# A change to a kernel

A Trainium2 kernel in raw Bass. Each change is traced through the code before it is run; then its result is given, and at the end why.

## The inputs

The reference program's inputs, by name, type and shape:

~~~text
L0_attn_x: float32 [4, 1024, 256]
L0_attn_Wq: float32 [256, 256]
L0_attn_Wk: float32 [256, 256]
L0_attn_Wv: float32 [256, 256]
L0_attn_Wf1: float32 [256, 32]
L0_attn_Wf2: float32 [32, 256]
L0_attn_Wbeta: float32 [256, 8]
L0_attn_Wog1: float32 [256, 32]
L0_attn_Wog2: float32 [32, 256]
L0_attn_norm_w: float32 [256]
L0_attn_Wo: float32 [256, 256]
L0_ffn_w1: float32 [8, 1024, 256]
L0_ffn_w2: float32 [8, 256, 512]
L0_ffn_router_w: float32 [8, 256]
~~~

## The kernel

This version passes the check below. Parts that the changes do not touch are left out, as marked.

~~~python
import numpy as np
from contextlib import ExitStack
from dataclasses import dataclass
import concourse.bass as bass
from concourse import mybir
F32 = mybir.dt.float32
I32 = mybir.dt.int32
U32 = mybir.dt.uint32
ALU = mybir.AluOpType
ACT = mybir.ActivationFunctionType
AX = mybir.AxisListType
P = 128
BATCH, SEQ, DIM = 4, 1024, 256
TOKENS = BATCH * SEQ
KCH = DIM // P
EXPERTS, INNER, TOPK = 8, 512, 2
TILES = TOKENS // P
ICH = INNER // P
LN_EPS = 1e-5
SLOTS = TOKENS * TOPK // P + EXPERTS - 1
PAIRS = SLOTS // 2
# ... lines 22 to 28 stand in the diff
XW = DIM + 4
# ... lines 30 to 37 stand in the diff
RANK = 32
EPS = 1e-6
CT = 16
SUB = 2 * CT
UN = 16
PT = CT * UN
PASSES = SEQ // PT
# ... lines 45 to 47 left out
LOW, PAIR = 3, 2
# ... lines 49 to 54 left out
def clear(nc, sems):
# ... lines 56 to 59 left out
    with nc.Block() as block:
        @block.sync
        def _(sp):
# ... lines 63 to 65 left out
        def _(act):
# ... lines 67 to 69 left out
        def _(dve):
# ... lines 71 to 90 left out
    link(dve.scalar_tensor_tensor(out=tmp[:, :], in0=tmp[:, :], scalar=-0.5, in1=var[:, :], op0=ALU.mult, op1=ALU.mult))
    link(dve.scalar_tensor_tensor(out=root[:, :], in0=tmp[:, :], scalar=1.5, in1=root[:, :], op0=ALU.add, op1=ALU.mult))
class Counting:
    def __init__(self, lasting, s_own):
        self.ones, self.row, self.s_own, self.links = lasting["ones"], lasting["row"], s_own, 0
        k = 64
        self.LT = self.row[:, 0:k]
        self.EXPERT, self.FIRST = (self.row[:, k + EXPERTS * i:k + EXPERTS * (i + 1)] for i in range(2))
        k += 2 * EXPERTS
        self.STEPS, self.COUNT = self.row[:, k:k + TOKENS // P], self.row[:, k + TOKENS // P:]
    def link(self, dve, ins):
        self.links += 1
        ins.then_inc(self.s_own, 1)
        dve.wait_ge(self.s_own, self.links)
class Routing(Counting):
    def __init__(self, table, lasting, sb, sem, banks, rw, ident, rows, slot_u):
        super().__init__(lasting, sem("r_own"))
        self.rw, self.ident, self.lower = rw, ident, lasting["lower"]
        self.next, self.token = table.next, table.token
        self.rows, self.slot_u = rows, slot_u
        self.stats, self.xt = sb("stats", [P, GT, 6]), [sb(f"xt{i}", [P, KCH, P]) for i in range(2)]
# ... lines 112 to 118 left out
        self.p_t, self.p_g, self.p_c = banks
        (self.s_stat, self.s_var, self.s_ln, self.s_std, self.s_xn, self.s_tr, self.s_xt, self.s_gate, self.s_sub, self.s_exp,
         self.s_both, self.s_cnt, self.s_rows) = (
            sem("r_" + n) for n in "stat var ln std xn tr xt gate sub exp both cnt rows".split())
# ... lines 123 to 127 left out
    def load(sp, lasting, cst, s_cst):
        for n in ("lower", "ones", "row", "part"):
            sp.dma_start(lasting[n][:, :], cst[n]).then_inc(s_cst, 16)
# ... lines 131 to 134 left out
    def stats_vector(self, dve, x, i):
        dve.bn_stats(self.stats[:, i, :], x[:, i, :]).then_inc(self.s_stat, 1)
    def moments_vector(self, dve, g):
        r = self
        def link(ins):
            r.link(dve, ins)
        dve.wait_ge(r.s_stat, GT * (g + 1))
        dve.tensor_tensor(r.mean[:, :], r.stats[:, :, 1], r.stats[:, :, 4], ALU.add)
        dve.tensor_tensor(r.dm[:, :], r.stats[:, :, 1], r.stats[:, :, 4], ALU.subtract)
        link(dve.tensor_tensor(r.var[:, :], r.stats[:, :, 2], r.stats[:, :, 5], ALU.add))
        dve.tensor_tensor(r.dm[:, :], r.dm[:, :], r.dm[:, :], ALU.mult)
        dve.tensor_scalar(r.mean[:, :], r.mean[:, :], 0.5, None, ALU.mult)
        link(dve.tensor_scalar(r.var[:, :], r.var[:, :], 1.0 / DIM, LN_EPS, ALU.mult, ALU.add))
        dve.scalar_tensor_tensor(out=r.var[:, :], in0=r.dm[:, :], scalar=0.25, in1=r.var[:, :],
                                 op0=ALU.mult, op1=ALU.add).then_inc(r.s_var, 1)
# ... lines 150 to 158 left out
    def row_vector(self, dve, g, x, i):
        r, b = self, g % len(self.rows)
        dve.tensor_scalar(r.rows[b][:, i, 0:DIM], x[:, i, :], r.mean[:, i:i + 1], r.rstd[:, i:i + 1],
                          ALU.subtract, ALU.mult).then_inc(r.s_xn, 1)
    def logits_vector(self, dve, g):
        r = self
        logits = r.p_g[g].rearrange("p (i e) -> p i e", e=EXPERTS)
# ... lines 166 to 181 left out
        def link(ins):
            r.link(dve, ins)
# ... lines 184 to 190 left out
        def link(ins):
            r.link(dve, ins)
# ... lines 193 to 204 left out
        def link(ins):
            r.link(dve, ins)
# ... lines 207 to 216 left out
        def link(ins):
            r.link(dve, ins)
# ... lines 219 to 228 left out
        def link(ins):
            r.link(dve, ins)
        dve.wait_ge(r.s_cnt, 2 * (g + 1))
        before = r.p_c[g][0].rearrange("p (i e) -> p i e", e=EXPERTS)
# ... lines 233 to 240 left out
    def place_vector(self, dve, g):
        r, b = self, g % len(self.rows)
        def link(ins):
            r.link(dve, ins)
# ... lines 245 to 247 left out
        dve.tensor_copy(r.slot_u[b][:, :, :], r.slot_f[:, :, :]).then_inc(r.s_rows, 1)
    def std_scalar(self, act, g):
        act.wait_ge(self.s_var, g + 1)
        act.activation(self.rstd[:, :], self.var[:, :], ACT.Ln).then_inc(self.s_ln, 1)
        act.wait_ge(self.s_ln, g + 1)
        act.activation(self.rstd[:, :], self.rstd[:, :], ACT.Exp, scale=-0.5).then_inc(self.s_std, 1)
# ... lines 254 to 286 left out
    def late_turn_tensor(self, pe, g, q):
        r, b, n = self, g % len(self.rows), GT * g + 2 * q
        pe.wait_ge(r.s_xn, n + 2)
        pe.wait_ge(r.s_xt, n)
        for i in range(2):
            for k in range(KCH):
                t = pe.transpose(r.late[:, i * DIM + k * P:i * DIM + (k + 1) * P], r.rows[b][:, 2 * q + i, k * P:(k + 1) * P], r.ident[:, :])
            t.then_inc(r.s_tr, 1)
    def late_turn_scalar(self, act, g, q):
        r, n = self, GT * g + 2 * q
        act.wait_ge(r.s_tr, n + 2)
        act.wait_ge(r.s_gate, n)
        for i in range(2):
            act.copy(r.xt[i][:, :, :].rearrange("p k t -> p (k t)"), r.late[:, i * DIM:(i + 1) * DIM]).then_inc(r.s_xt, 1)
    def late_gate_tensor(self, pe, g, q):
        r, n = self, GT * g + 2 * q
        pe.wait_ge(r.s_xt, n + 2)
        for i in range(2):
            for k in range(KCH):
                t = pe.matmul(r.p_g[g][:, (2 * q + i) * EXPERTS:(2 * q + i + 1) * EXPERTS], r.xt[i][:, k, :], r.rw[:, k, :], start=(k == 0), stop=(k == KCH - 1))
            t.then_inc(r.s_gate, 1)
    def count_tensor(self, pe, g):
        r = self
        pe.wait_ge(r.s_both, g + 1)
        if g > 0:
            pe.wait_ge(r.s_rows, g)
        flat = r.both[:, :, :].rearrange("p i e -> p (i e)")
        pe.matmul(r.p_c[g][0], r.lower[:, :], flat, start=True, stop=True).then_inc(r.s_cnt, 1)
        pe.matmul(r.p_c[g][1], r.ones[:, :], flat, start=True, stop=True).then_inc(r.s_cnt, 1)
def scatter(pool, rows, slot_u, xs, s_scat, tiles=range(GT)):
    for i in tiles:
# ... lines 318 to 324 stand in the diff
        self.next, self.token, self.used = sb("next", [P, EXPERTS]), sb("token", [P, GT]), sb("used", [P, EXPERTS + 1])
        self.s_tab, self.s_tail = sem("t_tab"), sem("t_tail")
    def room(self, sb, sem):
        self.need = sb("need", [P, EXPERTS, TOKENS // P])
        self.cnt, self.ntile, self.tend, self.free, self.step = (sb(n, [P, EXPERTS]) for n in ("cnt", "ntile", "tend", "free", "step"))
        self.done, self.tile_f = sb("done", [P, SLOTS, EXPERTS]), sb("tile_f", [P, SLOTS])
        self.s_zero = sem("t_zero")
    def empty(self, pool, rows, part):
        pool.memset(rows[:, :], 0.0).then_inc(self.s_zero, 1)
        pool.wait_ge(self.s_zero, 1)
        pool.tensor_scalar(rows[:, DIM:DIM + 1], part, float(TOKENS), None, ALU.add)
        pool.memset(rows[:, XW - 1:XW], -1.0).then_inc(self.s_zero, 1)
# ... lines 337 to 344 left out
    def entries_vector(self, dve, link, r, a, b):
        t = self
        big, count, done = [P, b - a, EXPERTS], r.COUNT[:, a:b], t.done[:, a:b, :]
        link(dve.tensor_tensor(done, count.unsqueeze(2).to_broadcast(big), t.tend[:, :].unsqueeze(1).to_broadcast(big), ALU.is_ge))
        link(dve.tensor_reduce(t.tab_f[:, a:b], done, AX.X, ALU.add))
        dve.tensor_scalar(t.tab_f[:, a:b], t.tab_f[:, a:b], float(EXPERTS - 1), None, ALU.min)
        link(dve.tensor_tensor(done, done, t.free[:, :].unsqueeze(1).to_broadcast(big), ALU.mult))
        link(dve.tensor_reduce(t.tile_f[:, a:b], done, AX.X, ALU.add))
        link(dve.tensor_tensor(t.tile_f[:, a:b], t.tile_f[:, a:b], count, ALU.add))
    def full_vector(self, dve, r):
        t = self
        def link(ins):
            r.link(dve, ins)
        t.count_vector(dve, link, r, P - 1)
        link(dve.tensor_tensor_scan(t.tend[:, :], r.ones[:, 0:EXPERTS], t.ntile[:, :], 0.0, ALU.mult, ALU.add))
# ... lines 360 to 370 stand in the diff
            r.link(dve, ins)
# ... lines 372 to 378 stand in the diff
    def rest_entries_vector(self, dve, r):
# ... lines 380 to 390 stand in the diff
            sp.wait_ge(self.s_tail, 1)
        row = sp.value_load(self.tail[0:1, e:e + 1], min_val=0, max_val=XS_SPARE - P)
        sp.dma_start(xs[bass.ds(row, P), :], empty[:, :]).then_inc(s, 16)
def spare_rows(eng, empty, xs, s):
    for m in range(SPARE_TILES):
        eng.dma_start(xs[XS_SPARE + m * P:XS_SPARE + (m + 1) * P, :], empty[:, :]).then_inc(s, 16)
def ffn_first(nc, tag, x_in, x1, a, xs, pool_sems):
    with ExitStack() as ctx:
        sems = []
        def sb(name, shape, dt=F32):
            return ctx.enter_context(nc.sbuf_tensor(f"{tag}_{name}", shape, dt))
        def sem(name):
            sems.append(ctx.enter_context(nc.semaphore(f"{tag}_{name}")))
            return sems[-1]
# ... lines 405 to 419 stand in the diff
            for g in range(GROUPS):
                for b in range(BATCH):
                    sp.dma_start(x[g][:, 2 * b:2 * b + 2, :], x_in[b * SEQ + g * PT:b * SEQ + (g + 1) * PT, :].rearrange("(i p) d -> p i d", p=P)).then_inc(s_x[g], 16)
                if g == 0:
                    sp.dma_start(ident[:, :], a["ident"]).then_inc(s_cst, 16)
                    sp.dma_start(rw[:, :, :], a["rwt"]).then_inc(s_cst, 16)
                    Routing.load(sp, lasting, a, s_cst)
            for g in range(GROUPS):
                sp.wait_ge(s_x[g], 16 * BATCH)
                for b in range(BATCH):
# ... lines 430 to 469 stand in the diff
            for g in range(LEAD):
# ... lines 471 to 479 stand in the diff
        sems = []
        def sb(name, shape, dt=F32):
            return ctx.enter_context(nc.sbuf_tensor(f"{tag}_{name}", shape, dt))
        def sem(name):
            sems.append(ctx.enter_context(nc.semaphore(f"{tag}_{name}")))
            return sems[-1]
        psum = [ctx.enter_context(nc.psum_tensor(f"{tag}_bank{i}", [P, 512], F32)) for i in range(8)]
        ident, rw, s_copy = sb("ident", [P, P]), sb("rw", [P, KCH, EXPERTS]), sem("copy")
        s_id, s_cst, s_x, s_init = sem("id"), sem("cst"), sem("x"), sem("init")
        x, empty = sb("x", [P, GT, DIM]), sb("empty", [P, XW])
        lasting = Routing.lasting(sb, a)
        table.room(sb, sem)
        r = Routing(table, lasting, sb, sem, (psum[0:2], [late_gate(psum)], [late_counts(psum)]), rw, ident,
                    [sb("rows", [P, GT, XW])], [sb("slot_u", [P, TOPK, GT], U32)])
        def first_sync(sp):
            wts.load(sp, a, range(1))
            sp.dma_start(ident[:, :], a["ident"]).then_inc(s_id, 16)
        def next_sync(sp, load):
            sp.wait_ge(wts.s, 32)
# ... lines 499 to 505 stand in the diff
            for m in range(AHEAD, AHEAD + 2):
                load(m, m % 2)
        def first_scalar(act):
            act.preload_act_table_set("silu_and_others")
        def first_tensor(pe):
            pe.wait_ge(s_id, 16)
        def first_gpsimd(pool):
            pool.wait_ge(s_cst, 16 * 5)
            table.empty(pool, empty, lasting["part"][:, 0:1])
            pool.wait_ge(s_x, 16 * BATCH)
        def copy_out(sp):
            for g in range(GROUPS):
                rows = slice(g * TOKENS // GROUPS, (g + 1) * TOKENS // GROUPS)
                sp.dma_start(out[rows, :].rearrange("(p i) d -> p (i d)", p=P),
                             x2[rows, :].rearrange("(p i) d -> p (i d)", p=P)).then_inc(s_copy, 16)
# ... lines 521 to 528 stand in the diff
def late_counts(psum):
    return psum[7][:, P:P + GT * EXPERTS], psum[7][:, 2 * P:2 * P + GT * EXPERTS]
@dataclass
class Front:
    sync: object
    next_sync: object
    vector: object
    scalar: object
    tensor: object
    gpsimd: object
@dataclass
class Late:
    r: object
    g: int
    x: object
    s_x: object
    s_cst: object
    constants: int
    s_init: object
# ... lines 548 to 553 stand in the diff
        self.s = sem("w")
    def load(self, sp, a, which):
        for e in which:
            if e > 0:
                sp.wait_ge(self.s, 32 * e)
            sp.dma_start(self.w1[:, e * 2048:(e + 1) * 2048].rearrange("p (k f) -> p k f", k=KCH), a["w1t"][e]).then_inc(self.s, 16)
# ... lines 560 to 572 stand in the diff
    place = [sb(f"place{i}", [P, 1], U32) for i in range(2)]
    first, weight, place_f = ([sb(f"{n}{i}", [P, 1]) for i in range(2)] for n in ("first", "weight", "place_f"))
    s_out = [pool_sems["out0"], pool_sems["out1"]]
    w1, w2 = wts.w1, wts.w2
# ... lines 577 to 583 stand in the diff
    s_g, s_u, s_silu, s_act = sem("g"), sem("u"), sem("silu"), sem("act")
    s_now = [sem("gate_now"), sem("up_now")]
    s_y, s_ys, s_go = sem("y"), sem("ys"), sem("go")
# ... lines 587 to 593 stand in the diff
        else:
            eng.wait_ge(s_in[b], 16 * j + (16 - 8 * ahead))
    def fetch(eng, copy, m, b, half):
        e = eng.value_load(table.expert[0:1, bass.ds(m, 1)], min_val=0, max_val=EXPERTS - 1)
        eng.wait_ge(wts.s, e * 32 + 32)
        src = w1[:, :].rearrange("p (e k s f) -> p e k s f", e=EXPERTS, k=KCH, s=2)[:, bass.ds(e, 1), :, half, :]
        copy(half_now[half][b][:, :, :], src.rearrange("p e k f -> p (e k) f")).then_inc(s_now[half], 1)
    with nc.Block() as block:
        @block.sync
        def _(sp):
            def load(m, b):
                if not early(m, ahead):
# ... lines 606 to 612 stand in the diff
            for b in range(2):
# ... lines 614 to 629 stand in the diff
            if finish is not None:
                for b in range(2):
                    sp.wait_ge(s_out[b], 16 * (PAIRS + 1 - b))
                finish(sp)
        @block.tensor
        def _(pe):
# ... lines 636 to 664 left out
            def expert(m):
                return pe.value_load(table.expert[0:1, bass.ds(m, 1)], min_val=0, max_val=EXPERTS - 1)
            def step(j, b, last=False):
                m = 2 * j + b
                lead = isinstance(m, int) and m == 0
                if not last:
                    turn_rows(m + 1, j + (b == 1), 1 - b)
                up(m, b, 0)
                up(m, b, 1)
# ... lines 674 to 700 stand in the diff
            down(SLOTS - 1, 0, expert(SLOTS - 1))
# ... lines 702 to 714 stand in the diff
            def step(m, b, last=False):
                act.wait_ge(s_xT, m + 1)
                if not early(m):
                    act.wait_ge(s_u, m - 1)
                act.copy(rowsT[b][:, :], p_x).then_inc(s_xTs, 1)
                if isinstance(m, int):
                    route(m)
                act.wait_ge(s_g, m + 1)
                if not early(m):
                    act.wait_ge(s_y, m - 1)
                act.activation(inner[b][:, :], p_g[b][:, :], ACT.Silu).then_inc(s_silu, 1)
                if not last:
                    fetch(act, act.copy, m + 1, 1 - b, 0)
# ... lines 728 to 740 stand in the diff
        @block.vector
        def _(dve):
            def meta(m, j, b):
                arrived(dve, m, j, b)
                row = tile(m, b)
                if not early(m):
                    dve.wait_ge(s_ys, m - 1)
                dve.tensor_tensor(first[b][:, :], row[:, DIM + 3:DIM + 4], table.tab_f[:, bass.ds(m, 1)], ALU.is_equal).then_inc(s_first, 1)
# ... lines 749 to 760 left out
            def step(m, j, b, last=False):
                dve.wait_ge(s_silu, m + 1)
                dve.wait_ge(s_u, m + 1)
                dve.tensor_tensor(inner[b][:, :], inner[b][:, :], p_u[b][:, :], ALU.mult).then_inc(s_act, 1)
                if not last:
                    fetch(dve, dve.tensor_copy, m + 1, 1 - b, 1)
                if not (isinstance(m, int) and m == 0):
                    weigh(m - 1, j if b == 1 else j - 1, 1 - b)
# ... lines 769 to 815 stand in the diff
            weigh(SLOTS - 1, PAIRS, 0)
        @block.gpsimd
        def _(pool):
            def step(m, j, b):
                pool.wait_ge(s_ys, m + 1)
                if not (isinstance(m, int) and m == 0):
                    pool.wait_ge(s_out[1 - b], 16 * j if b == 0 else 16 * j + 16)
# ... lines 823 to 836 stand in the diff
            for b in range(2):
                pool.wait_ge(s_out[b], 16 * (PAIRS + 1 - b))
def attn_constants():
# ... lines 840 to 852 left out
def attn(nc, x1, x2, xs, w, f_scr, table, pool_sems):
    cst = w
    with ExitStack() as ctx:
        def last(name, shape, dt=F32):
            return ctx.enter_context(nc.sbuf_tensor(f"at_{name}", shape, dt))
        kept = []
        psum = [ctx.enter_context(nc.psum_tensor(f"at_bank{i}", [P, 512], F32)) for i in range(2)]
# ... lines 860 to 866 left out
        ident, headsum, headcol = last("ident", [P, P]), last("headsum", [P, P]), last("headcol", [P, HD])
# ... lines 868 to 880 left out
        for n in ("w", "init", "stat", "in0", "in1"):
            kept.append(ctx.enter_context(nc.semaphore(f"at_{n}")))
        s_w, s_init, s_stat, *s_x = kept
        begin = ctx.enter_context(ExitStack())
        first_rows = {n: begin.enter_context(nc.sbuf_tensor(f"begin_{n}", [P, BATCH * PT // P, DIM], F32)) for n in ("xa", "ya")}
        first_rows["stats"] = begin.enter_context(nc.sbuf_tensor("begin_stats", [P, BATCH * PT // P, 6], F32))
        with nc.Block() as block:
            @block.sync
            def _(sp):
                for b in range(BATCH):
                    sp.dma_start(first_rows["xa"][:, 2 * b:2 * b + 2, :], token_rows(x1, b * SEQ, PT // P)).then_inc(s_x[b // 2], 16)
# ... lines 892 to 902 left out
            def _(dve):
                dve.memset(epsk[:, :], EPS)
                dve.memset(eps4[:, :], 4 * EPS)
                dve.memset(mask[:, :], 1.0).then_inc(s_init, 1)
                dve.wait_ge(s_init, 1)
# ... lines 908 to 910 left out
                xa, stats = first_rows["xa"], first_rows["stats"]
                for h in range(2):
                    dve.wait_ge(s_x[h], 16 * BATCH // 2)
                    for i in range(h * BATCH * PT // P // 2, (h + 1) * BATCH * PT // P // 2):
                        dve.bn_stats(stats[:, i, :], xa[:, i, :]).then_inc(s_stat, 1)
# ... lines 916 to 920 left out
        def emission(tag):
            scope, sems = ExitStack(), []
            def sb(name, shape, dt=F32, at=scope):
                return at.enter_context(nc.sbuf_tensor(f"{tag}_{name}", shape, dt))
            def sem(name):
                sems.append(scope.enter_context(nc.semaphore(f"{tag}_{name}")))
                return sems[-1]
            return scope, sb, sem, sems
        def routing(sb, sem, banks):
            return Routing(table, lasting, sb, sem, banks, rw, ident, [kept_rows], [kept_slots])
# ... lines 931 to 934 left out
        def rows(sb, z, b, begins):
# ... lines 936 to 938 left out
                b["stats"] = sb("stats", [P, BATCH * PT // P, 6], at=z)
# ... lines 940 to 949 left out
        scope, sb, sem, sems = emission("begin")
# ... lines 951 to 961 left out
def between(nc, sb, sem, psum, prev, nxt, env, z, routing):
    (x2, xs, wq, wk, wo, wcat, wrank, ident, headsum, epsk, eps4, k, q, kb, gt, xT, fg, lf, table, pool_sems) = (
        env[n] for n in ("x2 xs wq wk wo wcat wrank ident headsum epsk eps4 k q kb gt xT fg lf table pool_sems").split())
    o, xr, xa, ya, stats = (z[n] for n in ("o", "xr", "xa", "ya", "stats"))
# ... lines 966 to 970 left out
    def rows(t, n, b, first=0):
        return t[bass.ds(first + b * SEQ + n * PT, PT), :].rearrange("(i p) d -> p i d", p=P)
    with ExitStack() as scope:
# ... lines 974 to 990 left out
        with nc.Block() as block:
            @block.sync
            def _(sp):
# ... lines 994 to 1002 left out
            def _(pool):
# ... lines 1004 to 1014 left out
            def _(pe):
# ... lines 1016 to 1078 left out
            def _(act):
# ... lines 1080 to 1149 left out
            def _(dve):
                n = [0]
                def link(ins):
                    n[0] += 1
                    ins.then_inc(s_dve, 1)
                    dve.wait_ge(s_dve, n[0])
# ... lines 1156 to 1210 left out
def decays_and_triangles(nc, sb, sem, psum, s, env, last=False):
# ... lines 1212 to 1214 left out
    with ExitStack() as outer:
# ... lines 1216 to 1226 left out
        with ExitStack() as scope:
# ... lines 1228 to 1236 left out
            kf, late = tb("kf", [P, PT]), tb("late", [P, 2, PT // 2])
            prod = [tb(f"prod{i}", [P, UN * FE]) for i in range(2)]
            if last:
                env["table"].room(tb, sem)
# ... lines 1241 to 1269 left out
            with nc.Block() as block:
# ... lines 1271 to 1422 left out
                def _(pe):
# ... lines 1424 to 1458 left out
                def _(sp):
# ... lines 1460 to 1467 left out
def pass_rows(t, n, b, first=0):
    return t[bass.ds(first + b * SEQ + n * PT, PT), :].rearrange("(i p) d -> p i d", p=P)
def invert(nc, scope, sb, sem, psum, s, env, a_sb, a_top, tk, s_tk, regroup):
    ident, ta, mask, xT, fg, wv, wrank, v, gt = (env[n] for n in "ident ta mask xT fg wv wrank v gt".split())
    def tb(name, shape):
        return sb(name, shape, at=scope)
# ... lines 1474 to 1480 left out
    KEYS, GROUPS = 4 * LOW, 6 * LOW
# ... lines 1482 to 1508 left out
        return bass.AP(tensor=tk, offset=first, ap=[[HQ * FE, P]] + inner)
    def inverse(eng):
        n = [0]
        def step(ins):
            n[0] += 1
            ins.then_inc(s_inv, 1)
            if n[0] > 1:
                eng.wait_ge(s_inv, n[0] - 1)
        for size, m in enumerate(SIZES):
# ... lines 1518 to 1546 left out
            def xmult(kk):
                rows = m - kk
                out = blk(tm, m, m, 0, m) if kk == 0 else pv[kk % 3][:, :, 0:rows, :]
                return eng.tensor_tensor(out, blk(tm, m + kk, rows, m + kk, m, di=0), z[:, :, kk:kk + 1, :].to_broadcast([P, blocks, rows, m]), ALU.mult)
            def xadd(kk):
                rows = m - kk
# ... lines 1553 to 1557 left out
    with nc.Block() as block:
        @block.sync
        def _(sp):
            regroup(sp, CHAINS - 1)
        @block.gpsimd
        def _(pool):
            scatter(pool, env["kept_rows"], env["kept_slots"], env["xs"], env["pool_sems"]["scat"])
            pool.wait_ge(env["pool_sems"]["scat"], (s + 1) * (16 * TOPK * GT))
        @block.tensor
        def _(pe):
# ... lines 1568 to 1601 left out
        def _(act):
            def zeros(shape):
                return bass.AP(tensor=mask, offset=0, ap=[[UN * GS, P]] + [[0, n] for n in shape])
            def rest():
# ... lines 1606 to 1655 left out
        def _(dve):
# ... lines 1657 to 1665 left out
def scan(nc, sb, sem, psum, s, env, z, nxt):
    k, q, kb, v, eg, ek, ta, S = (env[n] for n in "k q kb v eg ek ta S".split())
    o, xa, stats, s_pre, s_nxt = (z[n] for n in ("o", "xa", "stats", "pre", "nxt"))
# ... lines 1669 to 1672 left out
    with ExitStack() as scope:
# ... lines 1674 to 1690 left out
        with nc.Block() as block:
            @block.sync
            def _(sp):
# ... lines 1694 to 1701 left out
            def _(pool):
# ... lines 1703 to 1726 left out
            def _(pe):
# ... lines 1728 to 1762 left out
            def _(act):
# ... lines 1764 to 1771 left out
                def step(u, b, first, last):
                    for f in range(2):
                        act.wait_ge(s_u[f], u + 1)
                        if not (isinstance(u, int) and u == 0):
                            act.wait_ge(s_d[f], u)
                        act.copy(U[f][:, :, :].rearrange("p c v -> p (c v)"), b_u[f]).then_inc(s_U[f], 1)
                    for f in range(2):
                        act.wait_ge(s_dS[f], u + 1)
                        act.copy(o[:, HC * f:HC * f + HC, bass.ds(u * CT, CT)], b_p[f][:, :, SUB:KQ]).then_inc(s_O[f], 1)
                    if not last:
                        stage(u + 2, b, False)
# ... lines 1783 to 1792 left out
            def _(dve):
# ... lines 1794 to 1796 left out
                def step(u, b, last, row=None):
                    for f in range(2):
# ... lines 1799 to 1807 left out
                        dve.tensor_tensor(D[f][:, :, :], S[:, ch, :], eg[:, ch, bass.ds(u * GS + CT, 1)].to_broadcast([P, HC, HD]), ALU.mult).then_inc(s_dec[f], 1)
                    if not last:
                        turn(u + 1, 1 - b)
                    if row is not None:
                        dve.bn_stats(stats[:, bass.ds(row, 1), :].rearrange("p a s -> p (a s)"),
                                     xa[:, bass.ds(row, 1), :].rearrange("p a d -> p (a d)")).then_inc(s_stat, 1)
# ... lines 1814 to 1826 left out
                with dve.Fori(1, STAT // 2) as j:
                    for b in range(2):
                        step(2 * j + b, b, False)
                if nxt is not None:
                    dve.wait_ge(s_nxt, 16 * BATCH)
                with dve.Fori(STAT // 2, (STAT + NT) // 2) as j:
                    for b in range(2):
                        step(2 * j + b, b, False, 2 * j + b - STAT if nxt is not None else None)
                step(UN - 2, 0, False)
                step(UN - 1, 1, True)
                if nxt is not None:
                    dve.wait_ge(s_stat, NT)
def pool_dma_semaphores(nc, ctx, tag):
    return {n: ctx.enter_context(nc.semaphore(f"{tag}_{n}")) for n in ("scat", "out0", "out1")}
def macaron(nc, a, x, out):
    def scratch(name, shape):
        return nc.dram_tensor(name, shape, F32, kind="Internal").ap()
    with ExitStack() as ctx:
        pool_sems = [pool_dma_semaphores(nc, ctx, tag) for tag in ("pool1", "pool2")]
        x1, x2 = scratch("x1", [SUM_ROWS, DIM]), scratch("x2", [SUM_ROWS, DIM])
        xs = scratch("xs", [XS_ROWS + TOPK * GT * P, XW])
# ... lines 1848 to 1854 stand in the diff
    def chunks(w):
        return w.reshape(KCH, P, -1).transpose(1, 0, 2)
    w = {n: i["L0_attn_" + n] for n in "Wq Wk Wv Wf1 Wf2 Wbeta Wog1 Wog2 norm_w Wo".split()}
    return {
        "x": i["L0_attn_x"].reshape(TOKENS, DIM),
# ... lines 1860 to 1880 left out
~~~

## The check

Each version is built for the chip and then run in the instruction-level simulator with its race detector on. The run must end, and the outputs must be finite and agree with the reference within bounds. A version can fail by a data race, a semaphore race, a deadlock, NaN or inf, wrong values, a read of memory that it has not written, or a refusal by the build. The simulator fills memory that was never written with NaN and refuses most reads of bytes that still belong to an earlier tile. The race detector takes semaphore waits and drains, with what follows from them, as order. Queue order serves between TensorE's matmuls and transposes, except in the row-tile case below; on another engine it does not order a compute instruction's write after an earlier compute instruction's read, whatever the distance. It also counts as data races, when nothing orders them, two engines on one PSUM bank and 32-partition quadrant, reads included; two matmuls from different row tiles of one tiling mode into one bank and quadrant; and two Pool instructions in which different Q7 cores both read or both write the same 16 partitions, the cores being counted from each operand's start partition. A wait on an engine's compute instruction covers its earlier compute instructions. Most reads of SBUF or PSUM bytes last written under another tensor's name are refused, padding included.

## Change 1, to the kernel above

~~~diff
--- before.py
+++ after.py
@@ -22,7 +22,7 @@
 assert SLOTS == 2 * PAIRS + 1
 SPARE_TILES = EXPERTS - 1
 AHEAD = 10
-FULL = 32
+READY = 4
 ROOM = TOKENS + P
 XS_SPARE = EXPERTS * ROOM
 XS_ROWS = XS_SPARE + SPARE_TILES * P
@@ -30,8 +30,7 @@
 SUM_ROWS = TOKENS + P
 GROUPS = 4
 GT = TOKENS // P // GROUPS
-LEAD = GROUPS - 1
-assert FULL % 2 == 0 and FULL * P <= LEAD * (TOKENS // GROUPS) * TOPK - EXPERTS * (P - 1)
+LEAD, CHOSEN = 2, GROUPS - 1
 HEADS, HD = 8, 32
 HQ = P // HD
 CHAINS = (HEADS // HQ) * BATCH
@@ -318,7 +317,8 @@
         for c in range(TOPK):
             pool.indirect_dma_start(xs, bass.IndirectOffsetOnAxis(ap=slot_u[:, c, i:i + 1], axis=0), rows[:, i, :], None).then_inc(s_scat, 16)
 class Table:
-    def __init__(self, sb, sem):
+    def __init__(self, sb, sem, groups):
+        self.full = (groups * (TOKENS // GROUPS) * TOPK - EXPERTS * (P - 1)) // (2 * P) * 2
         self.tab_f = sb("tab_f", [P, SLOTS])
         self.expert, self.tile = sb("tab_e", [1, SLOTS], I32), sb("tab_t", [1, SLOTS], I32)
         self.tail = sb("tail", [1, EXPERTS], I32)
@@ -360,11 +360,11 @@
         dve.tensor_scalar(t.free[:, :], t.ntile[:, :], -1.0, float(ROOM // P), ALU.mult, ALU.add)
         dve.memset(t.used[:, EXPERTS:EXPERTS + 1], 0.0)
         link(dve.tensor_tensor(t.step[:, :], t.tend[:, :], t.ntile[:, :], ALU.subtract))
-        link(dve.tensor_scalar(t.step[:, :], t.step[:, :], float(FULL), None, ALU.min))
-        link(dve.scalar_tensor_tensor(out=t.used[:, 0:EXPERTS], in0=t.tend[:, :], scalar=float(FULL), in1=t.step[:, :], op0=ALU.min, op1=ALU.subtract))
-        t.entries_vector(dve, link, r, 0, FULL)
-        dve.tensor_copy(t.expert[:, 0:FULL], t.tab_f[0:1, 0:FULL]).then_inc(t.s_tab, 1)
-        dve.tensor_copy(t.tile[:, 0:FULL], t.tile_f[0:1, 0:FULL]).then_inc(t.s_tab, 1)
+        link(dve.tensor_scalar(t.step[:, :], t.step[:, :], float(t.full), None, ALU.min))
+        link(dve.scalar_tensor_tensor(out=t.used[:, 0:EXPERTS], in0=t.tend[:, :], scalar=float(t.full), in1=t.step[:, :], op0=ALU.min, op1=ALU.subtract))
+        t.entries_vector(dve, link, r, 0, t.full)
+        dve.tensor_copy(t.expert[:, 0:t.full], t.tab_f[0:1, 0:t.full]).then_inc(t.s_tab, 1)
+        dve.tensor_copy(t.tile[:, 0:t.full], t.tile_f[0:1, 0:t.full]).then_inc(t.s_tab, 1)
     def rest_vector(self, dve, r):
         t = self
         def link(ins):
@@ -372,7 +372,7 @@
         dve.tensor_copy(t.tail[:, :], t.next[0:1, :]).then_inc(t.s_tail, 1)
         t.count_vector(dve, link, r, 0)
         link(dve.tensor_tensor(t.ntile[:, :], t.ntile[:, :], t.used[:, 0:EXPERTS], ALU.subtract))
-        link(dve.tensor_tensor_scan(t.tend[:, :], r.ones[:, 0:EXPERTS], t.ntile[:, :], float(FULL), ALU.mult, ALU.add))
+        link(dve.tensor_tensor_scan(t.tend[:, :], r.ones[:, 0:EXPERTS], t.ntile[:, :], float(t.full), ALU.mult, ALU.add))
         link(dve.tensor_tensor(t.step[:, :], t.used[:, 1:EXPERTS + 1], t.used[:, 0:EXPERTS], ALU.subtract))
         link(dve.tensor_tensor(t.step[:, :], t.step[:, :], t.ntile[:, :], ALU.subtract))
         link(dve.tensor_scalar(t.free[:, :], t.step[:, :], float(ROOM // P), None, ALU.add))
@@ -380,11 +380,11 @@
         t = self
         def link(ins):
             r.link(dve, ins)
-        t.entries_vector(dve, link, r, FULL, SLOTS)
-        dve.tensor_copy(t.expert[:, FULL:SLOTS], t.tab_f[0:1, FULL:SLOTS]).then_inc(t.s_tab, 1)
-        rest = t.tile_f[0:1, FULL:SLOTS]
-        link(dve.tensor_scalar(rest, rest, t.used[0:1, 0:1], float(FULL), ALU.add, ALU.subtract))
-        dve.tensor_copy(t.tile[:, FULL:SLOTS], rest).then_inc(t.s_tab, 1)
+        t.entries_vector(dve, link, r, t.full, SLOTS)
+        dve.tensor_copy(t.expert[:, t.full:SLOTS], t.tab_f[0:1, t.full:SLOTS]).then_inc(t.s_tab, 1)
+        rest = t.tile_f[0:1, t.full:SLOTS]
+        link(dve.tensor_scalar(rest, rest, t.used[0:1, 0:1], float(t.full), ALU.add, ALU.subtract))
+        dve.tensor_copy(t.tile[:, t.full:SLOTS], rest).then_inc(t.s_tab, 1)
     def tail_rows(self, sp, e, empty, xs, s):
         if e == 0:
             sp.wait_ge(self.s_zero, 2)
@@ -405,15 +405,15 @@
         psum = [ctx.enter_context(nc.psum_tensor(f"{tag}_bank{i}", [P, 512], F32)) for i in range(8)]
         ident, rw = sb("ident", [P, P]), sb("rw", [P, KCH, EXPERTS])
         wts = Weights(sb, sem)
-        table = Table(sb, sem)
+        table = Table(sb, sem, LEAD)
         s_cst, s_init, s_copy = sem("cst"), sem("init"), sem("copy")
         s_x = [sem(f"x{g}") for g in range(GROUPS)]
         x = [sb(f"x{i}", [P, GT, DIM]) for i in range(GROUPS)]
         empty = sb("empty", [P, XW])
         lasting = Routing.lasting(sb, a)
         table.room(sb, sem)
-        p_g = [psum[2 + g % 2][:, 0:GT * EXPERTS] for g in range(LEAD)] + [late_gate(psum)]
-        p_c = [(psum[4][:, 0:GT * EXPERTS], psum[5][:, 0:GT * EXPERTS])] * LEAD + [late_counts(psum)]
+        p_g = [psum[2 + g % 2][:, 0:GT * EXPERTS] for g in range(CHOSEN)] + [late_gate(psum)]
+        p_c = [(psum[4][:, 0:GT * EXPERTS], psum[5][:, 0:GT * EXPERTS])] * CHOSEN + [late_counts(psum)]
         r = Routing(table, lasting, sb, sem, (psum[0:2], p_g, p_c), rw, ident, [sb(f"rows{i}", [P, GT, XW]) for i in range(GROUPS)],
                     [sb(f"slot_u{i}", [P, TOPK, GT], U32) for i in range(GROUPS)])
         def first_sync(sp):
@@ -430,40 +430,47 @@
                     sp.dma_start(token_rows(x1, b * SEQ + g * PT, PT // P), x[g][:, 2 * b:2 * b + 2, :]).then_inc(s_copy, 16)
             sp.wait_ge(table.s_zero, 2)
             spare_rows(sp, empty, xs, s_init)
-            wts.load(sp, a, range(EXPERTS))
+            wts.load(sp, a, range(READY))
+            sp.wait_ge(s_copy, 16 * BATCH * LEAD)
+        def next_sync(sp, load):
+            for m in range(2, AHEAD):
+                load(m, m % 2)
+            wts.load(sp, a, range(READY, EXPERTS))
+            for m in range(AHEAD, AHEAD + 2):
+                load(m, m % 2)
         def first_vector(dve):
             dve.wait_ge(s_cst, 16 * 6)
             r.link(dve, Routing.start(dve, table, lasting))
-            for g in range(LEAD + 1):
-                if g < LEAD:
-                    dve.wait_ge(s_x[g], 16 * BATCH)
-                    for i in range(GT):
-                        r.stats_vector(dve, x[g], i)
-                    r.moments_vector(dve, g)
+            for g in range(CHOSEN + 1):
+                dve.wait_ge(s_x[g], 16 * BATCH)
+                for i in range(GT):
+                    r.stats_vector(dve, x[g], i)
+                r.moments_vector(dve, g)
                 if g > 0:
                     r.logits_vector(dve, g - 1)
-                if g < LEAD:
+                if g < CHOSEN:
                     r.norm_vector(dve, g, x[g])
                 if g > 0:
                     r.choose_vector(dve, g - 1)
-            table.full_vector(dve, r)
+                if g == LEAD:
+                    table.full_vector(dve, r)
         def first_scalar(act):
             act.preload_act_table_set("natural_log_exp_and_others")
-            for g in range(LEAD + 1):
-                if g < LEAD:
-                    r.std_scalar(act, g)
+            for g in range(CHOSEN + 1):
+                r.std_scalar(act, g)
                 if g > 0:
                     r.choose_scalar(act, g - 1)
-                if g < LEAD:
+                if g < CHOSEN:
                     r.turn_scalar(act, g)
+            act.preload_act_table_set("silu_and_others")
         def first_tensor(pe):
             pe.wait_ge(s_cst, 16 * 6)
-            for g in range(LEAD + 1):
+            for g in range(CHOSEN + 1):
                 if g > 0:
                     r.count_tensor(pe, g - 1)
-                if g < LEAD:
+                if g < CHOSEN:
                     r.gate_tensor(pe, g)
-            pe.wait_ge(r.s_rows, LEAD)
+            pe.wait_ge(r.s_rows, CHOSEN)
         def first_gpsimd(pool):
             pool.wait_ge(s_cst, 16 * 6)
             table.empty(pool, empty, lasting["part"][:, 0:1])
@@ -471,9 +478,12 @@
                 pool.wait_ge(r.s_rows, g + 1)
                 scatter(pool, r.rows[g], r.slot_u[g], xs, pool_sems["scat"])
             pool.wait_ge(s_copy, 16 * BATCH * GROUPS)
-        first = Front(first_sync, None, first_vector, first_scalar, first_tensor, first_gpsimd)
-        late = Late(r, LEAD, x[LEAD], s_x[LEAD], s_cst, 16 * 6, s_init, SPARE_TILES, empty, 16 * TOPK * GT * LEAD)
-        experts(nc, sb, sem, psum, a, ident, table, wts, xs, x1, pool_sems, first, late, 0)
+        spent = [t[:, :, :].rearrange("p i d -> p (i d)") for t in x[0:LEAD]]
+        ahead = [spent[m % LEAD][:, m // LEAD * XW:(m // LEAD + 1) * XW] for m in range(AHEAD)]
+        first = Front(first_sync, next_sync, first_vector, first_scalar, first_tensor, first_gpsimd)
+        late = Late(r, CHOSEN, x[CHOSEN], s_x[CHOSEN], s_cst, 16 * 6, s_init, SPARE_TILES, empty, 16 * TOPK * GT * LEAD,
+                    [LEAD, CHOSEN], Slots(None, None, 0, 1, 6, 8, 9, 13))
+        experts(nc, sb, sem, psum, a, ident, table, wts, xs, x1, pool_sems, first, late, ahead)
         clear(nc, sems)
 def ffn_second(nc, tag, a, table, x2, out, xs, pool_sems):
     with ExitStack() as ctx:
@@ -499,7 +509,7 @@
             for m in range(2, AHEAD):
                 load(m, m % 2)
             for b in range(BATCH):
-                sp.dma_start(x[:, 2 * b:2 * b + 2, :], token_rows(x2, b * SEQ + LEAD * PT, PT // P)).then_inc(s_x, 16)
+                sp.dma_start(x[:, 2 * b:2 * b + 2, :], token_rows(x2, b * SEQ + CHOSEN * PT, PT // P)).then_inc(s_x, 16)
             sp.dma_start(rw[:, :, :], a["rwt"]).then_inc(s_cst, 16)
             Routing.load(sp, lasting, a, s_cst)
             wts.load(sp, a, range(1, EXPERTS))
@@ -521,8 +531,10 @@
             sp.wait_ge(s_copy, 16 * GROUPS)
         wts = Weights(sb, sem)
         first = Front(first_sync, next_sync, None, first_scalar, first_tensor, first_gpsimd)
-        late = Late(r, 0, x, s_x, s_cst, 16 * 5, s_init, 0, empty, 16 * TOPK * GT * PASSES)
-        experts(nc, sb, sem, psum, a, ident, table, wts, xs, x2, pool_sems, first, late, AHEAD, copy_out)
+        late = Late(r, 0, x, s_x, s_cst, 16 * 5, s_init, 0, empty, 16 * TOPK * GT * PASSES,
+                    [0], Slots(2, 4, 6, 7, 12, 14, 15, 19))
+        ahead = [sb(f"ahead{i}", [P, XW])[:, :] for i in range(AHEAD)]
+        experts(nc, sb, sem, psum, a, ident, table, wts, xs, x2, pool_sems, first, late, ahead, copy_out)
         clear(nc, sems)
 def late_gate(psum):
     return psum[7][:, 0:GT * EXPERTS]
@@ -548,6 +560,18 @@
     spares: int
     empty: object
     scattered: int
+    groups: list
+    slots: object
+@dataclass
+class Slots:
+    stats: object
+    moments: object
+    rows: int
+    turns: int
+    logits: int
+    shares: int
+    ranks: int
+    scatters: int
 class Weights:
     def __init__(self, sb, sem):
         self.w1, self.w2 = sb("w1", [P, EXPERTS * KCH * 2 * INNER]), sb("w2", [P, EXPERTS * ICH * DIM])
@@ -560,13 +584,9 @@
             sp.dma_start(self.w2[:, e * 1024:(e + 1) * 1024].rearrange("p (k f) -> p k f", k=ICH), a["w2t"][e]).then_inc(self.s, 16)
 def token_rows(t, first, count):
     return t[first:first + count * P, :].rearrange("(i p) d -> p i d", p=P)
-STATS, MOMENTS, ROWS, TURNS = 2, 4, 6, 7
-LOGITS, SHARES, RANKS, SCATTERS = 12, 14, 15, 20
-COUNTS = RANKS + 1
-assert COUNTS % 2 == 0 and LOGITS % 2 == 0 and (RANKS + 7) % 2 == 0 and (SCATTERS + GT) % 2 == 0 and SCATTERS + GT < FULL - 2
-def experts(nc, sb, sem, psum, a, ident, table, wts, xs, total, pool_sems, first_of, late, ahead, finish=None):
+def experts(nc, sb, sem, psum, a, ident, table, wts, xs, total, pool_sems, first_of, late, rows_ahead, finish=None):
     rows = [sb(f"tile{i}", [P, XW]) for i in range(2)]
-    rows_ahead = [sb(f"ahead{i}", [P, XW]) for i in range(ahead)]
+    ahead = len(rows_ahead)
     rowsT = [sb(f"tileT{i}", [P, KCH * P]) for i in range(2)]
     inner = [sb(f"inner{i}", [P, ICH * P]) for i in range(2)]
     yout = [sb(f"yout{i}", [P, DIM]) for i in range(2)]
@@ -577,7 +597,8 @@
     half_now = [[sb(f"{n}{i}", [P, KCH, INNER]) for i in range(2)] for n in ("gate_now", "up_now")]
     p_x, p_y = psum[0][:, 0:DIM], psum[6][:, 0:DIM]
     p_g, p_u = [psum[2], psum[3]], [psum[4], psum[5]]
-    r, g = late.r, late.g
+    r, g, at, full = late.r, late.g, late.slots, table.full
+    gathered = 16 * TOPK * GT * len(late.groups)
     r.late = psum[1]
     s_in, s_ahead = [sem(f"in{i}") for i in range(2)], [sem(f"ahead{i}") for i in range(ahead)]
     s_xT, s_xTs, s_first, s_place, s_wt = sem("xT"), sem("xTs"), sem("first"), sem("place"), sem("wt")
@@ -587,7 +608,7 @@
     def early(m, first=0):
         return isinstance(m, int) and m < first + 2
     def tile(m, b):
-        return rows_ahead[m] if early(m, ahead - 2) else rows[b]
+        return rows_ahead[m] if early(m, ahead - 2) else rows[b][:, :]
     def arrived(eng, m, j, b):
         if early(m, ahead - 2):
             eng.wait_ge(s_ahead[m], 16)
@@ -606,7 +627,7 @@
                     sp.wait_ge(s_xT, m - 1)
                     sp.wait_ge(s_wt, m - 1)
                 t = sp.value_load(table.tile[0:1, bass.ds(m, 1)], min_val=0, max_val=XS_SPARE // P + SPARE_TILES - 1)
-                sp.dma_start(tile(m, b)[:, :], xs[bass.ds(t * P, P), :]).then_inc(s_ahead[m] if early(m, ahead - 2) else s_in[b], 16)
+                sp.dma_start(tile(m, b), xs[bass.ds(t * P, P), :]).then_inc(s_ahead[m] if early(m, ahead - 2) else s_in[b], 16)
             first_of.sync(sp)
             sp.wait_ge(table.s_tab, 2)
             sp.wait_ge(pool_sems["scat"], late.scattered)
@@ -614,16 +635,16 @@
                 load(b, b)
             if first_of.next_sync is not None:
                 first_of.next_sync(sp, load)
-            with sp.Fori(ahead // 2 + 1, (FULL - EXPERTS) // 2) as j:
+            with sp.Fori(ahead // 2 + 1, (full - EXPERTS) // 2) as j:
                 for b in range(2):
                     load(2 * j + b, b)
             for e in range(EXPERTS):
-                load(FULL - EXPERTS + e, e % 2)
+                load(full - EXPERTS + e, e % 2)
                 table.tail_rows(sp, e, late.empty, xs, late.s_init)
             sp.wait_ge(late.s_init, 16 * (late.spares + EXPERTS))
-            sp.wait_ge(pool_sems["scat"], late.scattered + 16 * TOPK * GT)
+            sp.wait_ge(pool_sems["scat"], late.scattered + gathered)
             sp.wait_ge(table.s_tab, 4)
-            with sp.Fori(FULL // 2, PAIRS) as j:
+            with sp.Fori(full // 2, PAIRS) as j:
                 for b in range(2):
                     load(2 * j + b, b)
             load(SLOTS - 1, 0)
@@ -674,27 +695,27 @@
                 if not lead:
                     down(m - 1, 1 - b, expert(m - 1))
             def route(m):
-                if m == TURNS:
+                if m == at.turns:
                     pe.wait_ge(late.s_cst, late.constants)
-                if TURNS < m <= TURNS + GT // 2:
-                    r.late_gate_tensor(pe, g, m - TURNS - 1)
-                if TURNS <= m < TURNS + GT // 2:
-                    r.late_turn_tensor(pe, g, m - TURNS)
-                if m == COUNTS:
+                if at.turns < m <= at.turns + GT // 2:
+                    r.late_gate_tensor(pe, g, m - at.turns - 1)
+                if at.turns <= m < at.turns + GT // 2:
+                    r.late_turn_tensor(pe, g, m - at.turns)
+                if m == at.ranks + 1:
                     r.count_tensor(pe, g)
             first_of.tensor(pe)
             pe.wait_ge(table.s_tab, 2)
             turn_rows(0, 0, 0)
             step(0, 0)
             step(0, 1)
-            for m in range(2, COUNTS + 2):
+            for m in range(2, at.ranks // 2 * 2 + 2):
                 step(m // 2, m % 2)
                 route(m)
-            with pe.Fori(COUNTS // 2 + 1, FULL // 2) as j:
+            with pe.Fori(at.ranks // 2 + 1, full // 2) as j:
                 step(j, 0)
                 step(j, 1)
             pe.wait_ge(table.s_tab, 4)
-            with pe.Fori(FULL // 2, PAIRS) as j:
+            with pe.Fori(full // 2, PAIRS) as j:
                 step(j, 0)
                 step(j, 1)
             step(PAIRS, 0, last=True)
@@ -702,13 +723,13 @@
         @block.scalar
         def _(act):
             def route(m):
-                if m == MOMENTS + 1:
+                if at.moments is not None and m == at.moments + 1:
                     act.preload_act_table_set("natural_log_exp_and_others")
                     r.std_scalar(act, g)
                     act.preload_act_table_set("silu_and_others")
-                if TURNS < m <= TURNS + GT // 2:
-                    r.late_turn_scalar(act, g, m - TURNS - 1)
-                if m == LOGITS + 1:
+                if at.turns < m <= at.turns + GT // 2:
+                    r.late_turn_scalar(act, g, m - at.turns - 1)
+                if m == at.logits + 1:
                     act.preload_act_table_set("natural_log_exp_and_others")
                     r.choose_scalar(act, g)
                     act.preload_act_table_set("silu_and_others")
@@ -728,13 +749,13 @@
             first_of.scalar(act)
             act.wait_ge(table.s_tab, 2)
             fetch(act, act.copy, 0, 0, 0)
-            for m in range(LOGITS + 2):
+            for m in range(at.logits // 2 * 2 + 2):
                 step(m, m % 2)
-            with act.Fori(LOGITS // 2 + 1, FULL // 2 - 1) as j:
+            with act.Fori(at.logits // 2 + 1, full // 2 - 1) as j:
                 for b in range(2):
                     step(2 * j + b, b)
             act.wait_ge(table.s_tab, 4)
-            with act.Fori(FULL // 2 - 1, PAIRS) as j:
+            with act.Fori(full // 2 - 1, PAIRS) as j:
                 for b in range(2):
                     step(2 * j + b, b)
             step(SLOTS - 1, 0, last=True)
@@ -769,47 +790,46 @@
                 if not last:
                     meta(m + 1, j + (b == 1), 1 - b)
             def route(m):
-                if m == STATS:
+                if m == at.stats:
                     dve.wait_ge(late.s_x, 16 * BATCH)
                     dve.wait_ge(late.s_cst, late.constants)
-                if STATS <= m < STATS + 2:
-                    for i in range((m - STATS) * GT // 2, (m - STATS + 1) * GT // 2):
+                if at.stats is not None and at.stats <= m < at.stats + 2:
+                    for i in range((m - at.stats) * GT // 2, (m - at.stats + 1) * GT // 2):
                         r.stats_vector(dve, late.x, i)
-                if m == MOMENTS:
+                if m == at.moments:
                     r.moments_vector(dve, g)
-                if m == ROWS:
+                if m == at.rows:
                     r.refine_vector(dve, g)
-                if ROWS <= m < ROWS + GT // 2:
+                if at.rows <= m < at.rows + GT // 2:
                     for i in range(2):
-                        r.row_vector(dve, g, late.x, 2 * (m - ROWS) + i)
-                if m == LOGITS:
+                        r.row_vector(dve, g, late.x, 2 * (m - at.rows) + i)
+                if m == at.logits:
                     r.logits_vector(dve, g)
-                if m == SHARES:
+                if m == at.shares:
                     r.share_vector(dve, g)
-                if m == RANKS:
+                if m == at.ranks:
                     r.rank_vector(dve, g)
-                if m == RANKS + 1:
+                if m == at.ranks + 1:
                     r.pick_vector(dve, g)
-                if m == RANKS + 2:
                     r.note_vector(dve, g)
-                if m == RANKS + 3:
+                if m == at.ranks + 2:
                     r.slot_vector(dve, g)
-                if m == RANKS + 4:
+                if m == at.ranks + 3:
                     r.place_vector(dve, g)
-                if m == RANKS + 5:
+                if m == at.ranks + 4:
                     table.rest_vector(dve, r)
-                if m == RANKS + 6:
+                if m == at.ranks + 5:
                     table.rest_entries_vector(dve, r)
             if first_of.vector is not None:
                 first_of.vector(dve)
             dve.wait_ge(table.s_tab, 2)
             fetch(dve, dve.tensor_copy, 0, 0, 1)
             meta(0, 0, 0)
-            for m in range(RANKS + 7):
+            for m in range(at.ranks // 2 * 2 + 6):
                 step(m, m // 2, m % 2)
                 route(m)
             dve.wait_ge(table.s_tab, 4)
-            with dve.Fori((RANKS + 7) // 2, PAIRS) as j:
+            with dve.Fori(at.ranks // 2 + 3, PAIRS) as j:
                 for b in range(2):
                     step(2 * j + b, j, b)
             step(SLOTS - 1, PAIRS, 0, last=True)
@@ -823,14 +843,20 @@
                 pool.sem_inc(s_go, 1)
                 pool.indirect_dma_start(total, bass.IndirectOffsetOnAxis(ap=place[b][:, 0:1], axis=0), yout[b][:, :], None,
                                         compute_op=ALU.add).then_inc(s_out[b], 16)
+            def route(m, n, at):
+                if m == at:
+                    pool.wait_ge(r.s_rows, n + 1)
+                if at <= m < at + GT:
+                    b = n % len(r.rows)
+                    scatter(pool, r.rows[b], r.slot_u[b], xs, pool_sems["scat"], range(m - at, m - at + 1))
             first_of.gpsimd(pool)
-            for m in range(SCATTERS + GT):
+            last = (at.scatters + GT + 1) // 2
+            for m in range(2 * last):
+                for n in late.groups[:-1]:
+                    route(m, n, 0)
+                route(m, g, at.scatters)
                 step(m, m // 2, m % 2)
-                if m == SCATTERS:
-                    pool.wait_ge(r.s_rows, g + 1)
-                if m >= SCATTERS:
-                    scatter(pool, r.rows[g % len(r.rows)], r.slot_u[g % len(r.rows)], xs, pool_sems["scat"], range(m - SCATTERS, m - SCATTERS + 1))
-            with pool.Fori((SCATTERS + GT) // 2, PAIRS) as j:
+            with pool.Fori(last, PAIRS) as j:
                 for b in range(2):
                     step(2 * j + b, j, b)
             step(SLOTS - 1, PAIRS, 0)
@@ -1848,7 +1874,7 @@
         ffn_first(nc, "ffn1", x, x1, a, xs, pool_sems[0])
         def sb(name, shape, dt=F32):
             return ctx.enter_context(nc.sbuf_tensor(f"table_{name}", shape, dt))
-        table = Table(sb, lambda n: ctx.enter_context(nc.semaphore(f"table_{n}")))
+        table = Table(sb, lambda n: ctx.enter_context(nc.semaphore(f"table_{n}")), CHOSEN)
         attn(nc, x1, x2, xs, a, scratch("f", [CHAINS, HQ, UN * FE]), table, pool_sems[1])
         ffn_second(nc, "ffn2", a, table, x2, out, xs, pool_sems[1])
 def layouts(i):
~~~

### Trace

1. The hunks in order.
   - Constants: `FULL = 32` goes, `READY = 4` comes; `LEAD` 3 becomes 2, `CHOSEN` = 3.
   - `Table` gets `self.full` from `groups`; `full_vector`, `rest_vector`, `rest_entries_vector` use it.
   - `ffn_first`: `Table(sb, sem, LEAD)`; `p_g`, `p_c` sized by CHOSEN; `first_sync` loads 4 experts and waits `s_copy`; a new `next_sync`; vector, scalar, tensor loops run to CHOSEN+1; the table is built at g == 2; stage-1 rows of group 3 are prepared early.
   - `ahead` tiles become slices of `x[0]`, `x[1]`.
   - `Late` gains `groups` and `slots`; `experts` takes `rows_ahead`.
   - Routing steps come from `at`; pool `route` scatters groups 2 and 3; the scatter moves before `step`.
   - `attn` side: `Table(..., CHOSEN)`.

2. Sizes. TOKENS/GROUPS = 1024, SLOTS = 71, PAIRS = 35. For groups = 2: (4096 - 1016)//256*2 = 12*2 = 24. For groups = 3: (6144 - 1016)//256*2 = 40. The former FULL was 32, under 5128/128 = 40.06, so 40 full tiles are guaranteed. For two groups 3080/128 = 24.06, so 24 are guaranteed. Both are even.

3. Second stage with full = 40. `sp.Fori(ahead//2+1, (40-8)//2)` is 6 to 16; m = 12..31, then 32..39, then 40..69, then 70. No gap. Scatters 19..22 finish before step 23; rest entries at ranks+5 = 20.

4. First stage, SP order: loads 0,1 in `load(b, b)`; next_sync loads 2..9, weights 4..7, then 10, 11; Fori(6, 8) loads 12..15; then 16..23 with tail rows; then waits for everything; then 24..70. Contiguous.

5. Does `load(m)` for m ≥ 10 in next_sync wait? `early(m, ahead)` is m < 12, so 10 and 11 have no wait, into `rows[0]`, `rows[1]`, which nothing used before. That closes.

6. Weights. `fetch` waits `wts.s >= e*32+32`; with expert e in 4..7 the load is issued after loads 2..9, which wait on no compute. `Weights.load` for e > 0 waits 32*e: for `range(READY, EXPERTS)` at e = 4 it waits 128, met by the first four experts. So each expert's pair has landed before the next starts, and one semaphore stays unambiguous.

7. Do the `ahead` slices fit? `spent[m % 2][:, m//2*260 : ...]`, m//2 up to 4, end 1300, within GT*DIM = 8*256 = 2048. The slices do not overlap. The tile is written under the name `x0`, and read as `x0`, so no foreign name arises.

8. Are x[0] and x[1] free when the tile DMA writes? Readers: the DVE's `stats_vector` and `norm_vector`, and the x1 copy. Copy: `first_sync` ends with `sp.wait_ge(s_copy, 16*BATCH*LEAD)` = 128. Is this wait exact? All 16 copies (4 groups) increment `s_copy`, issued g = 0,1,2,3 on one queue. By the count alone, 128 could be reached with increments from groups 2 and 3 while a copy of group 0 is unfinished. Completion is not FIFO across engines: the Trainium skill's DMA page says that a later DMA's early engine completions can fill the count ("one semaphore per in-flight slot").

9. Does anything else order the group-0 copies before the loads? Between copy issue and the wait: `sp.wait_ge(s_x[g], 64)` per group, which concerns inbound loads only; `table.s_zero`; `wts.load` waits, which are on the weights' semaphore. The pool's `pool.wait_ge(s_copy, 16 * BATCH * GROUPS)` = 256 is full and exact, but sits on Pool before its steps and gates nothing SP does before load(0). The SP then waits `table.s_tab` 2 (DVE) and `scat` 16*2*8*2 = 512. Scatter DMAs are issued by Pool in `first_gpsimd` before the pool's `s_copy` wait: `for g ...: wait r.s_rows; scatter`, then the wait. So `scat` >= 512 does not follow 256 on `s_copy`. No other wait of SP's is on `s_copy`.

10. So `load(0, 0)` writes x[0] cols 0..259, which a group-0 copy reads, and by the count alone the wait could be met by groups 2, 3 increments. Does a race detector count that? The wait is for 128 out of 256 possible increments by 16 DMAs, perhaps "a wait that different increments can meet". Are the copies perhaps separated, so that at the wait only 8 are issued? No: the loop `for g in range(GROUPS)` issues all copies before. The wait stands after all of them, so by the count alone different sets of eight could meet it.

11. Is such a pattern already used in passing code? `s_cst` waits are totals (6*16). `Weights.load` waits before each next. `s_x[g]` is one per group, with a full wait of 64. The `scat` semaphore: `sp.wait_ge(scat, late.scattered)` had been 16*16*3 = 768, and groups 0..2 were the only ones scattered until the late scatter. The late scatter came on Pool in step 20, following SP's tile loads by `s_ys`, hence ordered. That pattern was exact.

12. Now `scat` at 512: can group-2 scatters increment before SP's wait passes? In the new Pool `route(m, n, 0)` at m = 0 comes before `step(0)`, for `late.groups[:-1]` = [2]. It waits `r.s_rows >= 3`, then issues the m = 0 scatter of group 2, without waiting for `s_ys`. Before it, after its own scatters, `first_gpsimd` waits only `s_copy`. So while SP waits for 512, 16*TOPK = 32 more from group 2's tile 0 can arrive, meeting the count while a group-0/1 scatter is still unfinished. Both are SWDGE DMAs from Pool with no completion wait between them. Is it closed by another line? `r.s_rows` >= 3 is DVE's placement of group 2, following `table.full_vector`'s place in DVE order or not: `if g == LEAD: full_vector` runs at g = 2, and group 2's choose runs at g = 3, so s_tab comes first, but SP's wait on `scat` need not have passed. Step m = 1's scatter comes after `step(0)`, which waits `s_ys` 1, and so after load(0); only tile 0 of group 2 is the loose one. This is a wait that different increments can meet, and it would also let SP read xs rows not yet landed.

13. Remaining places. PE: `pe.wait_ge(r.s_rows, CHOSEN)` before experts makes DVE routing of group 2 end before banks are reused. Group 3 moments: DVE does stats and moments at g = 3, ACT does `std_scalar(3)`; `norm_vector` is skipped; `refine_vector` at rows = 0 reads rstd, its body unprinted. PE `route` runs from m = 2, turns = 1: m = 1 is a `step(0, 1)` without `route`! `if m == at.turns: pe.wait_ge(...)` and `late_turn_tensor(pe, g, 0)` apply at m = 1. Printed: `step(0, 0); step(0, 1); for m in range(2, ...): step; route(m)`. Does the step itself call `route`? The printed body of `step` ends with `down(m - 1, ...)`, and no route. So for stage 1 the pair q = 0 is never turned: at.turns <= m < at.turns+4 is m = 1..4, and m = 1 is skipped.

14. What follows: at m = 2, `late_gate_tensor(pe, g, 0)` waits `s_xt >= 24 + 2 = 26`. ACT's `late_turn_scalar(act, g, 0)` at m = 2 waits `s_tr >= n + 2` = 26, and only the missing q = 0 turn could raise s_tr from 24 to 26. PE calls `late_gate_tensor` first in `route(2)`, before `late_turn_tensor(1)`. So PE waits for `s_xt`, ACT waits for `s_tr`, each on the other: a cycle. Are s_tr and s_xt 24 there? `late_turn_tensor` waits `r.s_xt >= n` with n = 8*3 = 24, so the counters go one per tile and stand at 24 after three groups.

15. Could m = 0, 1 be routed within the lines left out? The tensor block's omitted lines 636 to 664 precede `expert`; `step`'s start and end are printed in whole: `turn_rows`, `up`, `up`, `if not lead: down`. `turn_rows` and `up` take (m, ...) and are unprinted, and with the former TURNS = 7 they had no cause to route. The hunk's `route` is defined after `step`. In the diff context `step(0, 0)`, `step(0, 1)` stand just before the loop. In stage 2 turns = 7, so it is fine there; in stage 1 Slots(None, None, 0, 1, 6, 8, 9, 13) gives turns = 1, and it is skipped.

16. Weighing. The missing turn at m = 1 is certain on every schedule and stalls stage 1: PE at `late_gate_tensor(…, 0)`, ACT at `late_turn_scalar(…, 0)`. The two semaphore suspicions (steps 10 and 12) are met earlier in time: `s_copy` at 128 comes before the first tile load, and a race detector judging by possible increments would report it before the stall. Yet is step 13 solid? The printed old loop, `range(2, COUNTS + 2)`, confirms that 0 and 1 are outside it. If the build searches for cycles, the stall could come first; in raw Bass the simulator runs until it stops, and a race is raised when the wait is met.

17. Correction to the weight of step 10: the copies of groups 0 and 1 may have finished in fact at the wait, since weights are loaded serially between; the detector, though, takes only waits and drains, with what follows from them, as order, and no line orders the group-2 and group-3 increments after the wait. The forecast is that the `s_copy` wait for 128 of 256 is reported first as a semaphore race, with the stall behind it.

Verdict before the run: it fails with a semaphore race (chance of passing: 4 in 100).

### Result

The version failed with a semaphore race.

~~~text
SemaphoreRace: Pool (I-3717) increments semaphore 100:pool1_scat from 512 to 528 and is not ordered after SP (I-117)'s wait for it >= 512, which can be met by Pool (I-3618) (incremented it to 16), Pool (I-3621) (incremented it to 32), Pool (I-3624) (incremented it to 48), Pool (I-3627) (incremented it to 64), Pool (I-3630) (incremented it to 80), Pool (I-3633) (incremented it to 96), Pool (I-3636) (incremented it to 112), Pool (I-3639) (incremented it to 128), Pool (I-3642) (incremented it to 144), Pool (I-3645) (incremented it to 160), Pool (I-3648) (incremented it to 176), Pool (I-3651) (incremented it to 192), Pool (I-3654) (incremented it to 208), Pool (I-3657) (incremented it to 224), Pool (I-3660) (incremented it to 240), Pool (I-3663) (incremented it to 256), Pool (I-3667) (incremented it to 272), Pool (I-3670) (incremented it to 288), Pool (I-3673) (incremented it to 304), Pool (
~~~

## Trying a fix

Step 12: I-3717 is group 2's first scatter, raising `pool1_scat` from 512 to 528 before `step(0)`, unordered with SP's wait (I-117). It belongs after `step(0)`. Step 10's `s_copy` wait, for 128 of 256, is made full too. Steps 13-14's skipped turn is mended too; odd `ranks` also end unrolled loops early.

~~~diff
--- before.py
+++ after.py
@@ -432,5 +432,5 @@
             spare_rows(sp, empty, xs, s_init)
             wts.load(sp, a, range(READY))
-            sp.wait_ge(s_copy, 16 * BATCH * LEAD)
+            sp.wait_ge(s_copy, 16 * BATCH * GROUPS)
         def next_sync(sp, load):
             for m in range(2, AHEAD):
@@ -707,10 +707,8 @@
             pe.wait_ge(table.s_tab, 2)
             turn_rows(0, 0, 0)
-            step(0, 0)
-            step(0, 1)
-            for m in range(2, at.ranks // 2 * 2 + 2):
+            for m in range((at.ranks + 1) // 2 * 2 + 2):
                 step(m // 2, m % 2)
                 route(m)
-            with pe.Fori(at.ranks // 2 + 1, full // 2) as j:
+            with pe.Fori((at.ranks + 1) // 2 + 1, full // 2) as j:
                 step(j, 0)
                 step(j, 1)
@@ -826,9 +824,9 @@
             fetch(dve, dve.tensor_copy, 0, 0, 1)
             meta(0, 0, 0)
-            for m in range(at.ranks // 2 * 2 + 6):
+            for m in range((at.ranks + 1) // 2 * 2 + 6):
                 step(m, m // 2, m % 2)
                 route(m)
             dve.wait_ge(table.s_tab, 4)
-            with dve.Fori(at.ranks // 2 + 3, PAIRS) as j:
+            with dve.Fori((at.ranks + 1) // 2 + 3, PAIRS) as j:
                 for b in range(2):
                     step(2 * j + b, j, b)
@@ -854,5 +852,5 @@
             for m in range(2 * last):
                 for n in late.groups[:-1]:
-                    route(m, n, 0)
+                    route(m, n, 1)
                 route(m, g, at.scatters)
                 step(m, m // 2, m % 2)
~~~

`step(0)` waits for `s_ys`, likely behind load 0 and so SP's wait. PE now routes m = 1. With `ranks` 9 and 15, PE had stopped at 9 and 15, before the count at 10 and 16; DVE at 13 and 19, before the rest entries at 14 and 20. Both loops now reach them, and each `Fori` starts where its loop ends. Group 2 scatters at 1 to 8, group 3 at 13 to 20. Left-out routing and space remain the risk. Chance of passing: 66 in 100.

The patched version passed the check.

The run bears out moving group 2's scatters behind `step(0)`: SP's wait stays exact, which cures the race (not run on a chip). Each of group 2's scatters comes one step later for it. The lines that raise `s_ys` are left out, so it is inferred that `step(0)`'s wait stands behind load 0. The failing run did not ask for the full `s_copy` wait. No run tested any hunk alone, and the first version stopped before any stall could show.

## Why change 1 failed

The deciding rule, for DMAs in flight on one semaphore: an increment that a wait did not count must be ordered after that wait, or after the increments that it counted. Before the change the late scatter followed `step(SCATTERS)`, whose `s_ys` wait gave that order. The Trainium skill's DMA page tells what a chip risks: a later DMA's early completions fill the count, so SP could load `xs` rows that have not landed (not run).

The trace in hindsight. The forecast was right, but its chosen pair was wrong: step 17 puts "the `s_copy` wait for 128 of 256" first, while the message names the scatter semaphore of step 12. Pool's own wait for all of `s_copy` stands before that scatter, so those increments had passed without a report, and steps 16 and 17 misjudge the checker. The patched version waits for all four groups.

Step 3, "Scatters 19..22 finish before step 23": GT = 8, so 19..26. Its "rest entries at ranks+5 = 20" was not reached: the vector loop ended at 19.

Steps 13 to 15 found a likely stall (not run), resting partly on unprinted bodies. They missed that the tensor loop ended before `count_tensor` in both stages (step 15's "fine there" holds for the turns alone), and that the vector loop ended before the rest entries in stage 1 too.

To carry over. When later DMAs move ahead of the step whose wait held them back, check that each new increment is ordered after every wait for a smaller count on their semaphore, or after the increments that the wait counts. When step numbers become parameters, recount each unrolled loop's first and last trip against every scheduled step.
